# A change to a kernel

A Trainium2 kernel in Tile for eight cores. Each change is traced through the code before it is run; then its result is given, and at the end why.

## The inputs

From the reference program:

~~~python
kernel_name = 'mk_seq_preln_d2_jaxref_r8_b7c2e4'
~~~

The reference program's inputs, by name, type and shape, before any split over the cores:

~~~text
L0_attn_x: bfloat16 [8, 1024, 128]
L0_attn_Wq: bfloat16 [256, 128]
L0_attn_Wkv_down: bfloat16 [64, 128]
L0_attn_Wk_up: bfloat16 [256, 64]
L0_attn_Wv_up: bfloat16 [256, 64]
L0_attn_Wo: bfloat16 [128, 256]
L0_ffn_gate_w: bfloat16 [14, 128]
L0_ffn_w1: bfloat16 [14, 128, 256]
L0_ffn_b1: bfloat16 [14, 256]
L0_ffn_w2: bfloat16 [14, 256, 128]
L0_ffn_b2: bfloat16 [14, 128]
L1_attn_Wq: bfloat16 [128, 128]
L1_attn_Wk: bfloat16 [128, 128]
L1_attn_Wv: bfloat16 [128, 128]
L1_attn_Wo: bfloat16 [128, 128]
L1_ffn_router_w: bfloat16 [8, 128]
L1_ffn_W1: bfloat16 [8, 128, 512]
L1_ffn_b1: bfloat16 [8, 512]
L1_ffn_W2: bfloat16 [8, 512, 128]
L1_ffn_b2: bfloat16 [8, 128]
~~~

## The kernel

This version passes the check below. Lines that stand in the diff are not repeated here, as marked.

~~~python
import math
from concourse import mybir, bass
import concourse.tile as tile
F32 = mybir.dt.float32
BF = mybir.dt.bfloat16
U32 = mybir.dt.uint32
AF = mybir.ActivationFunctionType
ALU = mybir.AluOpType
AX = mybir.AxisListType
ET = mybir.EngineType
GS = 256
NG = 4
TG = GS // 128
CSH = 0.5
def input_shard_spec():
    return {"L0_attn_x": (("core_a", "core_b", "hbm"), None, None)}
class K:
    pass
def kernel(tc, ins, outs):
    nc = tc.nc
    with (
        tc.tile_pool(name="wt", bufs=1) as wt,
        tc.tile_pool(name="sb", bufs=2) as sb,
        tc.tile_pool(name="big", bufs=2, space=bass.MemoryType.PSUM) as pbig,
        tc.tile_pool(name="pod", bufs=1, space=bass.MemoryType.PSUM) as pod,
        tc.tile_pool(name="pacc", bufs=1, space=bass.MemoryType.PSUM) as pacc,
        tc.tile_pool(name="pmisc", bufs=2, space=bass.MemoryType.PSUM) as pmisc,
# ... lines 28 to 107 stand in the diff
        for t in range(n):
# ... lines 109 to 118 stand in the diff
        for s_ in srcs:
            r = s_.shape[0]
            T.transpose(p[:kp, off:off + r], s_, idb[:r, :r])
            off += r
# ... lines 123 to 142 stand in the diff
        V.tensor_copy(xnT[:, cs], p[:, :512])
        p = misc([128, 512])
        T.matmul(p[:64, :], wkdT[:], xnT[:, cs], start=True, stop=True)
# ... lines 146 to 241 stand in the diff
        wT = sb.tile([E, GS], BF, name="wT" + nm, tag="wT" + nm)
# ... lines 243 to 285 stand in the diff
                for c in range(2):
                    T.matmul(hp[:, e, c], W.w1[:, 2 * ep + e, c * 128:(c + 1) * 128], s.n1c[:], start=True, stop=True)
            hh = sb.tile([128, 2, 2, GS], BF, name="hh", tag="hh", bufs=3)
# ... lines 289 to 315 stand in the diff
        qk = sb.tile([128, 2, GS], BF, name="qk", tag="qk")
        V.tensor_scalar(qk[:].rearrange("p a n -> p (a n)"), p[:, :2 * GS], 0.0, 1e-6, ALU.max, ALU.add)
# ... lines 318 to 407 stand in the diff
        with tc.collective(replica_groups=[list(range(8))], shared_outs=[ev[:]], sems=1) as cc:
            (recv,) = cc.sems
            inc = cc.remote_dma_broadcast_einops(ev[:], s.ob[:].rearrange("p t d -> p (t d)"), remote_sem=recv,
                                                 repeat="R p f -> S p R f")
            cc.wait_inc(recv, inc, acquire=[ev[:]])
# ... lines 413 to 445 stand in the diff
~~~

## The check

Each version is built for the chip and then run in the instruction-level simulator with its race detector on. The run must end, and the outputs must be finite and agree with the reference within bounds. A version can fail by a data race, a semaphore race, a deadlock, NaN or inf, wrong values, a read of memory that it has not written, or a refusal by the build. The simulator fills memory that was never written with NaN and refuses most reads of bytes that still belong to an earlier tile. Tile gives a tile its slot at its first write; tiles of one tag take their slots in the order in which the code first writes them, while other ready work may be reordered; a deadlock over slots is found when the kernel is built.

## Change 1, to the kernel above

~~~diff
--- before.py
+++ after.py
@@ -28,80 +28,50 @@
         tc.tile_pool(name="dr", bufs=2, space=bass.MemoryType.DRAM) as dr,
     ):
         body(tc, nc, ins, outs, wt, sb, pbig, pod, pacc, pmisc, dr)
+def weave(main, secs, rate=1):
+    for _ in main:
+        for s in secs:
+            for _ in range(rate):
+                next(s, None)
+def drain(*secs):
+    live = list(secs)
+    while live:
+        live = [s for s in live if next(s, 0) is None]
+def chain(*gens):
+    for g in gens:
+        yield from g
 def body(tc, nc, ins, outs, wt, sb, pbig, pod, pacc, pmisc, dr):
     V, S, G, T, Y = nc.vector, nc.scalar, nc.gpsimd, nc.tensor, nc.sync
-    def misc(shape, dt=F32):
+    def misc(shape=None, dt=F32):
         t = pmisc.tile([128, 512], F32, name="misc", tag="misc")
         return t if dt == F32 else t[:].bitcast(dt)
     x_bf = wt.tile([128, 8, 128], BF, name="x_bf")
     xin = ins["L0_attn_x"][0].rearrange("(t p) d -> p t d", p=128)
     for i in range(2):
         Y.dma_start(out=x_bf[:, 4 * i:4 * i + 4], in_=xin[:, 4 * i:4 * i + 4])
-    def load(name, shape, src, q):
-        t = wt.tile(shape, BF, name=name)
+    def load(name, shape, src, q, pool=None, tag=None):
+        t = (pool or wt).tile(shape, BF, name=name, **({"tag": tag} if tag else {}))
         q.dma_start(out=t[:], in_=src)
         return t
-    wq_n = load("wq_n", [128, 2, 128], ins["L0_attn_Wq"].rearrange("(c m) d -> m c d", m=128), S)
     wkd_n = load("wkd_n", [64, 128], ins["L0_attn_Wkv_down"][:, :], S)
     wku_n = load("wku_n", [128, 2, 64], ins["L0_attn_Wk_up"].rearrange("(c m) r -> m c r", m=128), S)
+    wq_n = load("wq_n", [128, 2, 128], ins["L0_attn_Wq"].rearrange("(c m) d -> m c d", m=128), S)
     wvu_n = load("wvu_n", [128, 2, 64], ins["L0_attn_Wv_up"].rearrange("(c m) r -> m c r", m=128), S)
-    wo_n = load("wo_n", [128, 256], ins["L0_attn_Wo"][:, :], Y)
-    gw_n = load("gw_n", [14, 128], ins["L0_ffn_gate_w"][:, :], Y)
-    w1_n = load("w1_n", [128, 14, 256], ins["L0_ffn_w1"].rearrange("e d f -> d e f"), Y)
-    b1_n = load("b1_n", [1, 3584], ins["L0_ffn_b1"].rearrange("e f -> (e f)").unsqueeze(0), Y)
-    w2_n = load("w2_n", [128, 14, 2, 128], ins["L0_ffn_w2"].rearrange("e (c f) d -> f e c d", f=128), Y)
-    b2_n = load("b2_n", [14, 128], ins["L0_ffn_b2"][:, :], Y)
-    lw_n = {}
-    for nm in ("Wq", "Wk", "Wv", "Wo"):
-        lw_n[nm] = load("l" + nm, [128, 128], ins["L1_attn_" + nm][:, :], Y)
-    rw_n = load("rw_n", [8, 128], ins["L1_ffn_router_w"][:, :], Y)
-    W1_n = load("W1_n", [128, 8, 512], ins["L1_ffn_W1"].rearrange("e d f -> d e f"), Y)
-    B1_n = load("B1_n", [1, 4096], ins["L1_ffn_b1"].rearrange("e f -> (e f)").unsqueeze(0), Y)
-    W2_n = load("W2_n", [128, 8, 4, 128], ins["L1_ffn_W2"].rearrange("e (c f) d -> f e c d", f=128), Y)
-    B2_n = load("B2_n", [8, 128], ins["L1_ffn_b2"][:, :], Y)
     idf = wt.tile([128, 128], F32, name="idf")
     idb = wt.tile([128, 128], BF, name="idb")
-    tri = wt.tile([128, 128], BF, name="tri")
     G.memset(idf[:], 0.0)
     G.affine_select(out=idf[:], in_=idf[:], compare_op=ALU.not_equal, fill=1.0, base=0,
                     pattern=[[-1, 128]], channel_multiplier=1)
     V.tensor_copy(idb[:], idf[:])
-    G.memset(tri[:], 1.0)
-    G.affine_select(out=tri[:], in_=tri[:], compare_op=ALU.is_ge, fill=0.0, base=0,
-                    pattern=[[1, 128]], channel_multiplier=-1)
-    ones = wt.tile([128, 128], BF, name="ones")
-    G.memset(ones[:], 1.0)
-    negc = wt.tile([128, 128], BF, name="negc")
-    G.memset(negc[:], -1.0 / 128.0)
-    posc = wt.tile([1, 128], BF, name="posc")
-    G.memset(posc[:], 1.0 / (128.0 * CSH))
     mhalf = wt.tile([128, 8], F32, name="mhalf")
     G.memset(mhalf[:], -0.5)
-    mone = wt.tile([128, 512], F32, name="mone")
-    G.memset(mone[:], -1.0)
-    ebase = wt.tile([128, 32], F32, name="ebase")
-    G.memset(ebase[:], math.e)
-    iota = wt.tile([128, 16], F32, name="iota")
-    G.iota(iota[:], pattern=[[1, 16]], base=0, channel_multiplier=0, allow_small_or_imprecise_dtypes=True)
-    bd = wt.tile([128, 128], BF, name="bd")
-    bdv = bd[:].rearrange("p (h m) -> p h m", m=8)
-    G.memset(bd[:], 1.0)
-    G.affine_select(out=bdv, in_=bdv, compare_op=ALU.is_ge, fill=0.0, base=0,
-                    pattern=[[-8, 16], [0, 8]], channel_multiplier=1)
-    G.affine_select(out=bdv, in_=bdv, compare_op=ALU.is_ge, fill=0.0, base=7,
-                    pattern=[[8, 16], [0, 8]], channel_multiplier=-1)
-    cvar = wt.tile([128, 4, 128], BF, name="cvar")
-    G.memset(cvar[:], 0.0)
-    cv5 = cvar[:].rearrange("p j (r v m) -> p j r v m", r=4, v=4)
-    for j in range(4):
-        G.memset(cv5[:, j, :, j, :], 1.0)
-    rvar = wt.tile([128, 4], F32, name="rvar")
-    rvb = misc([128, 512], BF)
-    for j in range(4):
-        T.transpose(rvb[:, j * 128:(j + 1) * 128], cvar[:, j], idb[:])
-    V.tensor_copy(rvar[:], rvb.rearrange("p (j c) -> p j c", c=128)[:, 0:4, 0])
-    def ln(x, n, outp, eps=1e-5, eng=None):
-        eng = eng or V
+    hmask = wt.tile([128, 4], F32, name="hmask")
+    G.memset(hmask[:], 1.0)
+    G.affine_select(out=hmask[:], in_=hmask[:], compare_op=ALU.is_ge, fill=0.0, base=0,
+                    pattern=[[-32, 4]], channel_multiplier=1)
+    G.affine_select(out=hmask[:], in_=hmask[:], compare_op=ALU.is_ge, fill=0.0, base=31,
+                    pattern=[[32, 4]], channel_multiplier=-1)
+    def ln(x, n, outp, eps=1e-5):
         st = sb.tile([128, 8, 6], F32, name="st", tag="st")
         mv = sb.tile([128, 8, 2], F32, name="mv", tag="mv")
         rs = sb.tile([128, 8], F32, name="rs", tag="rs")
@@ -109,10 +79,9 @@
             V.bn_stats(st[:, t], x[:, t])
         for t in range(n):
             V.bn_aggr(mv[:, t], st[:, t])
-        G.tensor_scalar(rs[:, :n], mv[:, :n, 1], eps, None, ALU.add)
-        G.tensor_tensor(rs[:, :n], rs[:, :n], mhalf[:, :n], ALU.pow)
+        G.tensor_scalar(rs[:, :n], mv[:, :n, 1], eps, -0.5, ALU.add, ALU.pow)
         for t in range(n):
-            eng.tensor_scalar(outp[:, t], x[:, t], mv[:, t, 0:1], rs[:, t:t + 1], ALU.subtract, ALU.mult)
+            V.tensor_scalar(outp[:, t], x[:, t], mv[:, t, 0:1], rs[:, t:t + 1], ALU.subtract, ALU.mult)
     def transposed(name, srcs, kp, dst_shape, dt=BF, copy=V.tensor_copy):
         p = misc([128, 512], BF)
         off = 0
@@ -123,20 +92,30 @@
         d = wt.tile(dst_shape, dt, name=name)
         copy(d[:], p[:kp, :off])
         return d
-    wqT = transposed("wqT", [wq_n[:, 0], wq_n[:, 1]], 128, [128, 256])
-    wkdT = transposed("wkdT", [wkd_n[:]], 128, [128, 64])
-    wkuT = transposed("wkuT", [wku_n[:, 0], wku_n[:, 1]], 64, [64, 256])
-    wvuT = transposed("wvuT", [wvu_n[:, 0], wvu_n[:, 1]], 64, [64, 256])
     xn = wt.tile([128, 8, 128], BF, name="xn")
     xnT = wt.tile([128, 1024], BF, name="xnT")
     qT = wt.tile([128, 2, 1024], BF, name="qT")
     kT = wt.tile([128, 2, 1024], BF, name="kT")
     latT = wt.tile([64, 1024], BF, name="latT")
-    v0 = wt.tile([128, 8, 256], BF, name="v0")
+    v33 = wt.tile([128, 8, 8, 33], BF, name="v33")
+    rall = wt.tile([128, NG, 2, TG * 4], F32, name="rall")
+    def qmask(g, eng):
+        qm = sb.tile([128, 8, GS], BF, name="qm", tag="qm")
+        for j in range(4):
+            for c in range(2):
+                eng.tensor_scalar(qm[:, 4 * c + j], qT[:, c, g * GS:(g + 1) * GS], hmask[:, j:j + 1], None, ALU.mult)
+        return qm
+    st = [K() for _ in range(NG)]
     for hf in range(2):
-        sl = slice(4 * hf, 4 * hf + 4)
+        ln(x_bf[:, 4 * hf:4 * hf + 4], 4, xn[:, 4 * hf:4 * hf + 4])
+        if hf == 0:
+            wkdT = transposed("wkdT", [wkd_n[:]], 128, [128, 64], copy=S.copy)
+            wkuT = transposed("wkuT", [wku_n[:, 0], wku_n[:, 1]], 64, [64, 256], copy=S.copy)
+            wqT = transposed("wqT", [wq_n[:, 0], wq_n[:, 1]], 128, [128, 256], copy=S.copy)
+            wvuT = transposed("wvuT", [wvu_n[:, 0], wvu_n[:, 1]], 64, [64, 256], copy=S.copy)
+    G.memset(v33[:, :, :, 32:33], 1.0)
+    for hf in range(2):
         cs = slice(512 * hf, 512 * hf + 512)
-        ln(x_bf[:, sl], 4, xn[:, sl])
         p = misc([128, 512], BF)
         for t in range(4):
             T.transpose(p[:, t * 128:(t + 1) * 128], xn[:, 4 * hf + t], idb[:])
@@ -146,96 +125,156 @@
         S.copy(latT[:, cs], p[:64, :])
         for c in range(2):
             p = misc([128, 512])
+            T.matmul(p[:], wqT[:, c * 128:(c + 1) * 128], xnT[:, cs], start=True, stop=True)
+            S.copy(qT[:, c, cs], p[:])
+            p = misc([128, 512])
             T.matmul(p[:], wkuT[:, c * 128:(c + 1) * 128], latT[:, cs], start=True, stop=True)
             V.tensor_copy(kT[:, c, cs], p[:])
-            p = misc([128, 512])
-            T.matmul(p[:], wqT[:, c * 128:(c + 1) * 128], xnT[:, cs], start=True, stop=True)
-            S.copy(qT[:, c, cs], p[:])
-        for tp in range(2):
-            p = misc([128, 512])
-            for u in range(2):
-                t = 4 * hf + 2 * tp + u
-                T.matmul(p[:, u * 256:(u + 1) * 256], latT[:, t * 128:(t + 1) * 128], wvuT[:], start=True, stop=True)
-            V.tensor_copy(v0[:, 4 * hf + 2 * tp:4 * hf + 2 * tp + 2], p[:].rearrange("p (u f) -> p u f", u=2))
+        if hf == 0:
+            st[0].qm = qmask(0, V)
+    def vproj(tp):
+        p = misc([128, 512])
+        for u in range(2):
+            t = 2 * tp + u
+            T.matmul(p[:, u * 256:(u + 1) * 256], latT[:, t * 128:(t + 1) * 128], wvuT[:], start=True, stop=True)
+        V.tensor_copy(v33[:, 2 * tp:2 * tp + 2, :, :32], p[:].rearrange("p (u h m) -> p u h m", u=2, m=32))
+    gate = wt.tile([1, 8], BF, name="gate")
+    w1_n = wt.tile([128, 14, 256], BF, name="w1_n")
+    V.tensor_copy(w1_n[0:1, 0, 0:1], xn[0:1, 0, 0:1])
+    Y.dma_start(out=w1_n[:], in_=ins["L0_ffn_w1"].rearrange("e d f -> d e f"))
+    b1_n = sb.tile([1, 4096], BF, name="b1_n", tag="wb0")
+    Y.dma_start(out=b1_n[:, :3584], in_=ins["L0_ffn_b1"].rearrange("e f -> (e f)").unsqueeze(0))
+    wo_n = load("wo_n", [128, 256], ins["L0_attn_Wo"][:, :], Y)
+    gw_n = load("gw_n", [14, 128], ins["L0_ffn_gate_w"][:, :], Y)
+    w2_n = load("w2_n", [128, 14, 2, 128], ins["L0_ffn_w2"].rearrange("e (c f) d -> f e c d", f=128), Y)
+    b2_n = load("b2_n", [14, 128], ins["L0_ffn_b2"][:, :], Y)
+    lw_n = {}
+    for nm in ("Wq", "Wk", "Wv", "Wo"):
+        lw_n[nm] = load("l" + nm, [128, 128], ins["L1_attn_" + nm][:, :], Y)
+    rw_n = load("rw_n", [8, 128], ins["L1_ffn_router_w"][:, :], Y)
+    W1_n = load("W1_n", [128, 8, 512], ins["L1_ffn_W1"].rearrange("e d f -> d e f"), Y)
+    B1_n = sb.tile([1, 4096], BF, name="B1_n", tag="wb0")
+    Y.dma_start(out=B1_n[:], in_=ins["L1_ffn_b1"].rearrange("e f -> (e f)").unsqueeze(0))
+    W2_n = load("W2_n", [128, 8, 4, 128], ins["L1_ffn_W2"].rearrange("e (c f) d -> f e c d", f=128), Y)
+    B2_n = load("B2_n", [8, 128], ins["L1_ffn_b2"][:, :], Y)
+    tri = wt.tile([128, 128], BF, name="tri")
+    G.memset(tri[:], 1.0)
+    G.affine_select(out=tri[:], in_=tri[:], compare_op=ALU.is_ge, fill=0.0, base=0,
+                    pattern=[[1, 128]], channel_multiplier=-1)
+    negc = wt.tile([128, 128], BF, name="negc")
+    G.memset(negc[:], -1.0 / 128.0)
+    posc = wt.tile([1, 128], BF, name="posc")
+    G.memset(posc[:], 1.0 / (128.0 * CSH))
+    mone = wt.tile([128, 8], F32, name="mone")
+    G.memset(mone[:], -1.0)
+    ebase = wt.tile([128, 32], F32, name="ebase")
+    G.memset(ebase[:], math.e)
+    iota = wt.tile([128, 16], F32, name="iota")
+    G.iota(iota[:], pattern=[[1, 16]], base=0, channel_multiplier=0, allow_small_or_imprecise_dtypes=True)
+    bd9 = wt.tile([128, 16, 9], F32, name="bd9")
+    G.memset(bd9[:], 1.0)
+    G.affine_select(out=bd9[:], in_=bd9[:], compare_op=ALU.is_ge, fill=0.0, base=0,
+                    pattern=[[-8, 16], [0, 9]], channel_multiplier=1)
+    G.affine_select(out=bd9[:], in_=bd9[:], compare_op=ALU.is_ge, fill=0.0, base=7,
+                    pattern=[[8, 16], [0, 9]], channel_multiplier=-1)
+    rvar = wt.tile([128, 4], F32, name="rvar")
+    V.tensor_reduce(rvar[:], bd9[:, :, 0].rearrange("p (r j) -> p j r", j=4), AX.X, ALU.add)
+    lstate = wt.tile([128, 16, 9], F32, name="lstate")
+    G.memset(lstate[:], 0.0)
     W = K()
     def late_weights():
+        for tp in range(1, 4):
+            vproj(tp)
+            yield
         W.woT = transposed("woT", [wo_n[:, 0:128], wo_n[:, 128:256]], 128, [128, 256])
+        yield
         W.gT = transposed("gT", [gw_n[:]], 128, [128, 14], F32)
+        yield
+        W.w1 = w1_n
+        yield from absorb(w1_n, b1_n, 3584)
+    def late_weights2():
         W.lqT = transposed("lqT", [lw_n["Wq"][:]], 128, [128, 128])
         W.lkT = transposed("lkT", [lw_n["Wk"][:]], 128, [128, 128])
+        yield
         W.lkvT = transposed("lkvT", [lw_n["Wk"][:], lw_n["Wv"][:]], 128, [128, 256])
+        yield
         W.loT = transposed("loT", [lw_n["Wo"][:]], 128, [128, 128])
         W.rT = transposed("rT", [rw_n[:]], 128, [128, 8], F32)
-        W.w1, W.W1 = w1_n, W1_n
-        for src, brow, dst, ne in ((w1_n, b1_n, W.w1, 3584), (W1_n, B1_n, W.W1, 4096)):
-            sf = src[:].rearrange("p e f -> p (e f)")
-            df = dst[:].rearrange("p e f -> p (e f)")
-            for o in range(0, ne, 512):
-                p = misc([128, 512])
-                T.matmul(p[:], negc[:], sf[:, o:o + 512], start=True, stop=False)
-                T.matmul(p[:], posc[:], brow[:, o:o + 512], start=False, stop=True)
-                V.tensor_tensor(df[:, o:o + 512], sf[:, o:o + 512], p[:], ALU.add)
+        yield
+        W.W1 = W1_n
+        yield from absorb(W1_n, B1_n, 4096)
+    def absorb(src, brow, ne):
+        sf = src[:].rearrange("p e f -> p (e f)")
+        for o in range(0, ne, 512):
+            p = misc([128, 512])
+            T.matmul(p[:], negc[:], sf[:, o:o + 512], start=True, stop=False)
+            T.matmul(p[:], posc[:], brow[:, o:o + 512], start=False, stop=True)
+            V.tensor_tensor(sf[:, o:o + 512], sf[:, o:o + 512], p[:], ALU.add)
+            yield
     scale = 32 ** -0.5
-    st = [K() for _ in range(NG)]
-    lstate = wt.tile([128, 136], F32, name="lstate")
-    G.memset(lstate[:], 0.0)
     def attention(g):
         s = st[g]
-        s.attnT = sb.tile([128, 2, GS], BF, name="attnT", tag="attnT")
-        q0 = g * GS
-        for pr in range(4):
-            c, r0 = pr // 2, 64 * (pr % 2)
-            od = pod.tile([128, 512], F32, name="od", tag="od")
-            for kp in range(4):
-                sp = pbig.tile([128, 2, 2, GS], F32, name="sp", tag="big")
-                for kk in range(2):
-                    kt = 2 * kp + kk
-                    for h in range(2):
-                        r = r0 + 32 * h
-                        T.matmul(sp[:, h, kk], kT[r:r + 32, c, kt * 128:(kt + 1) * 128],
-                                 qT[r:r + 32, c, q0:q0 + GS], start=True, stop=True)
-                P = sb.tile([128, 2, 2, GS], BF, name="P", tag="P", bufs=4)
+        s.an = sb.tile([128, TG, 8, 32], BF, name="an", tag="an")
+        S.preload_act_table_set("natural_log_exp_and_others")
+        state = K()
+        state.od = None
+        def pv(c, kt, P):
+            if kt == 0:
+                state.od = pod.tile([128, TG, 4, 33], F32, name="od", tag="od")
+            od = state.od
+            for h in range(4):
+                for t in range(TG):
+                    T.matmul(od[:, t, h], P[:, h, t * 128:(t + 1) * 128], v33[:, kt, 4 * c + h],
+                             start=(kt == 0 and h == 0 and t == 0), stop=kt == 7, skip_group_check=True)
+            if kt == 7:
+                r = rall[:, g, c].rearrange("p (t h) -> p t h", h=4)
+                V.reciprocal(r, od[:, :, :, 32])
+                V.tensor_tensor(s.an[:, :, 4 * c:4 * c + 4], od[:, :, :, :32],
+                                r.unsqueeze(3).to_broadcast([128, TG, 4, 32]), ALU.mult)
+        prev = None
+        for c in range(2):
+            for kt in range(8):
+                sp = pbig.tile([128, 4, GS], F32, name="sp", tag="big")
+                for hp in range(2):
+                    T.matmul(sp[:, 2 * hp:2 * hp + 2], kT[:, c, kt * 128:(kt + 1) * 128],
+                             s.qm[:, 4 * c + 2 * hp:4 * c + 2 * hp + 2], start=True, stop=True)
+                P = sb.tile([128, 4, GS], BF, name="P", tag="P", bufs=4)
                 S.activation(P[:], sp[:], AF.Exp, scale=scale)
-                for kk in range(2):
-                    kt = 2 * kp + kk
-                    for h in range(2):
-                        hd = 2 * pr + h
-                        T.matmul(od[32 * h:32 * h + 32, :GS], v0[:, kt, hd * 32:(hd + 1) * 32], P[:, h, kk],
-                                 start=kt == 0, stop=kt == 7)
-                        T.matmul(od[64 + 32 * h:96 + 32 * h, :GS], ones[:, :32], P[:, h, kk],
-                                 start=kt == 0, stop=kt == 7, tile_position=(0, 64 + 32 * h))
-            ds = sb.tile([64, GS], F32, name="ds", tag="ds")
-            V.tensor_copy(ds[:], od[64:128, :GS])
-            G.tensor_tensor(ds[:], ds[:], mone[:64, :GS], ALU.pow)
-            V.tensor_tensor(s.attnT[r0:r0 + 64, c], od[0:64, :GS], ds[:], ALU.mult)
-    def routing(lg, n, E):
+                if prev is not None:
+                    pv(*prev)
+                prev = (c, kt, P)
+                if c == 1 and kt == 3 and g + 1 < NG:
+                    st[g + 1].qm = qmask(g + 1, G)
+                yield
+        pv(*prev)
+    def routing(lg, n):
         mx = sb.tile([128, TG, 8], F32, name="mx", tag="mx")
         ix = sb.tile([128, TG, 8], U32, name="ix", tag="ix")
-        ex = sb.tile([128, TG, E], F32, name="ex", tag="ex%d" % E)
         for t in range(n):
             V.max(mx[:, t], lg[:, t])
+        for t in range(n):
             V.max_index(ix[:, t], mx[:, t], lg[:, t])
-        V.tensor_tensor(ex[:], lg[:], mx[:, :, 0:1].to_broadcast([128, n, E]), ALU.subtract)
-        G.tensor_tensor(ex[:].rearrange("p t e -> p (t e)"), ebase[:, :n * E],
-                        ex[:].rearrange("p t e -> p (t e)"), ALU.pow)
-        return mx, ix, ex
-    def norm_T(x, gT, E, want_c):
+        return mx, ix
+    def norm_T(x, gT, E, res):
         n = sb.tile([128, TG, 128], F32, name="nrm", tag="nrm", bufs=3)
         ln(x, TG, n)
+        yield
         p = misc([128, 512])
         for t in range(TG):
             T.transpose(p[:, t * 128:(t + 1) * 128], n[:, t], idf[:])
         nT = sb.tile([128, GS], F32, name="nT", tag="nT")
         V.tensor_copy(nT[:], p[:, :GS])
-        nc_ = sb.tile([128, GS], BF, name="nTc", tag="nTc", bufs=3)
+        nc_ = sb.tile([128, GS], BF, name="nTc", tag="nTc", bufs=4)
         G.tensor_scalar(nc_[:], nT[:], CSH, None, ALU.add)
+        yield
         p = misc([128, 512])
         for t in range(TG):
             T.matmul(p[:, t * E:(t + 1) * E], nT[:, t * 128:(t + 1) * 128], gT[:], start=True, stop=True)
         lg = sb.tile([128, TG, E], F32, name="lg", tag="lg%d" % E)
         V.tensor_copy(lg[:], p[:, :TG * E].rearrange("p (t e) -> p t e", e=E))
-        return n, nc_, lg
-    def bcast(wsel, E, nm):
+        res.n, res.nc, res.lg = n, nc_, lg
+        yield
+    def bcast(wsel, E, nm, res):
         p = misc([128, 512], BF)
         for t in range(TG):
             T.transpose(p[:E, t * 128:(t + 1) * 128], wsel[:, t], idb[:])
@@ -243,43 +282,72 @@
         V.tensor_copy(wT[:], p[:E, :GS])
         d = dr.tile([E, GS], BF, name="d" + nm, tag="d" + nm)
         Y.dma_start(out=d[:], in_=wT[:])
-        wb = sb.tile([128, E, GS], BF, name="wb" + nm, tag="wb" + nm)
-        Y.dma_start(out=wb[:].rearrange("p e n -> p (e n)"),
+        wb = sb.tile([128, 16 if E == 14 else E, GS], BF, name="wb" + nm, tag="wb" + nm)
+        Y.dma_start(out=wb[:, :E].rearrange("p e n -> p (e n)"),
                     in_=d[:].rearrange("e n -> (e n)").partition_broadcast(128))
-        return wT, wb
+        res.wT, res.wb = wT, wb
     def post(g):
         s = st[g]
+        p = misc([128, 512], BF)
+        for t in range(TG):
+            for c in range(2):
+                T.transpose(p[:, (c * TG + t) * 128:(c * TG + t + 1) * 128],
+                            s.an[:, t, 4 * c:4 * c + 4].rearrange("p h m -> p (h m)"), idb[:])
+        aT = sb.tile([128, 2, GS], BF, name="aT", tag="aT")
+        V.tensor_copy(aT[:], p[:, :2 * GS].rearrange("p (c n) -> p c n", c=2))
+        yield
         p = misc([128, 512])
         for t in range(TG):
             for c in range(2):
-                T.matmul(p[:, t * 128:(t + 1) * 128], s.attnT[:, c, t * 128:(t + 1) * 128],
+                T.matmul(p[:, t * 128:(t + 1) * 128], aT[:, c, t * 128:(t + 1) * 128],
                          W.woT[:, c * 128:(c + 1) * 128], start=c == 0, stop=c == 1)
         s.x1 = sb.tile([128, TG, 128], F32, name="x1", tag="x1")
         V.tensor_tensor(s.x1[:], p[:, :GS].rearrange("p (t d) -> p t d", d=128), x_bf[:, TG * g:TG * g + TG], ALU.add)
-        s.n1, s.n1c, lg = norm_T(s.x1[:], W.gT, 14, True)
-        mx, ix, ex = routing(lg, TG, 14)
+        yield
+        r = K()
+        yield from norm_T(s.x1[:], W.gT, 14, r)
+        s.n1, s.n1c, lg = r.n, r.nc, r.lg
+        mx, ix = routing(lg, TG)
+        ex = sb.tile([128, TG, 14], F32, name="ex", tag="ex")
+        V.tensor_tensor(ex[:], lg[:], mx[:, :, 0:1].to_broadcast([128, TG, 14]), ALU.subtract)
+        yield
         z = sb.tile([128, TG, 4], F32, name="z", tag="z")
+        S.activation(ex[:], ex[:], AF.Exp)
         V.tensor_tensor(z[:, :, 0:1], mx[:, :, 1:2], mx[:, :, 0:1], ALU.subtract)
         G.tensor_tensor(z[:, :, 0:1], ebase[:, :TG].unsqueeze(2), z[:, :, 0:1], ALU.pow)
+        yield
         V.tensor_reduce(z[:, :, 1], ex[:], AX.X, ALU.add)
         V.tensor_scalar(z[:, :, 2:3], z[:, :, 0:1], 1.0, None, ALU.add)
         V.scalar_tensor_tensor(z[:, :, 2:3], z[:, :, 1:2], 1e-10, z[:, :, 2:3], ALU.mult, ALU.max)
-        G.tensor_tensor(z[:, :, 2:3], z[:, :, 2:3], mone[:, :TG].unsqueeze(2), ALU.pow)
+        V.reciprocal(z[:, :, 2], z[:, :, 2])
         V.tensor_tensor(z[:, :, 3:4], z[:, :, 2:3], z[:, :, 0:1], ALU.mult)
         oh = sb.tile([128, 2, TG, 14], F32, name="oh", tag="oh")
         for k in range(2):
             V.tensor_tensor(oh[:, k], iota[:, None, :14].to_broadcast([128, TG, 14]),
                             ix[:, :, k:k + 1].to_broadcast([128, TG, 14]), ALU.is_equal)
+        for k in range(2):
             V.tensor_tensor(oh[:, k], oh[:, k], z[:, :, 2 + k:3 + k].to_broadcast([128, TG, 14]), ALU.mult)
         ws = sb.tile([128, TG, 14], BF, name="ws", tag="ws")
         V.tensor_tensor(ws[:], oh[:, 0], oh[:, 1], ALU.add)
-        s.wT, s.wb = bcast(ws, 14, "0")
+        yield
+        bcast(ws, 14, "0", s)
+        s.wT0, s.wb0 = s.wT, s.wb
+        yield
     def moe0(g):
         s = st[g]
-        acc = pacc.tile([128, 512], F32, name="acc", tag="acc")
-        for t in range(TG):
-            T.matmul(acc[:, t * 128:(t + 1) * 128], s.wT[:, t * 128:(t + 1) * 128], b2_n[:],
+        acc = pod.tile([128, 512], F32, name="acc", tag="od")
+        for t in range(TG):
+            T.matmul(acc[:, t * 128:(t + 1) * 128], s.wT0[:, t * 128:(t + 1) * 128], b2_n[:],
                      start=t == 0, stop=False, skip_group_check=True)
+        prev = None
+        def second(ep, hw):
+            for e in range(2):
+                for c in range(2):
+                    for t in range(TG):
+                        T.matmul(acc[:, t * 128:(t + 1) * 128], hw[:, e, c, t * 128:(t + 1) * 128],
+                                 w2_n[:, 2 * ep + e, c], start=False, stop=(ep == 6 and e == 1 and c == 1),
+                                 skip_group_check=True)
+        q = []
         for ep in range(7):
             hp = pbig.tile([128, 2, 2, GS], F32, name="hp", tag="big")
             for e in range(2):
@@ -289,27 +357,29 @@
             S.activation(hh[:], hp[:], AF.Gelu)
             hw = sb.tile([128, 2, 2, GS], BF, name="hw", tag="hw", bufs=3)
             for e in range(2):
-                V.tensor_tensor(hw[:, e], hh[:, e], s.wb[:, 2 * ep + e:2 * ep + e + 1].to_broadcast([128, 2, GS]), ALU.mult)
-            for e in range(2):
-                for c in range(2):
-                    for t in range(TG):
-                        T.matmul(acc[:, t * 128:(t + 1) * 128], hw[:, e, c, t * 128:(t + 1) * 128],
-                                 w2_n[:, 2 * ep + e, c], start=False, stop=(ep == 6 and e == 1 and c == 1),
-                                 skip_group_check=True)
+                V.tensor_tensor(hw[:, e], hh[:, e], s.wb0[:, 2 * ep + e:2 * ep + e + 1].to_broadcast([128, 2, GS]), ALU.mult)
+            q.append((ep, hw))
+            if len(q) > 2:
+                second(*q.pop(0))
+            yield
+        for a in q:
+            second(*a)
         t1 = sb.tile([128, TG, 128], F32, name="t1", tag="t1")
         V.tensor_tensor(t1[:], acc[:, :GS].rearrange("p (t d) -> p t d", d=128), s.n1[:], ALU.add)
-        G.tensor_scalar(t1[:], t1[:], 100.0, -100.0, ALU.min, ALU.max)
+        V.tensor_scalar(t1[:], t1[:], 100.0, -100.0, ALU.min, ALU.max)
         s.x2 = sb.tile([128, TG, 128], F32, name="x2", tag="x2")
         V.tensor_tensor(s.x2[:], t1[:], s.x1[:], ALU.add)
-    def linattn(g):
+    def linattn(g, pool=None):
         s = st[g]
         n2 = sb.tile([128, TG, 128], BF, name="n2", tag="n2")
         ln(s.x2[:], TG, n2)
+        yield
         p = misc([128, 512], BF)
         for t in range(TG):
             T.transpose(p[:, t * 128:(t + 1) * 128], n2[:, t], idb[:])
         n2T = sb.tile([128, GS], BF, name="n2T", tag="n2T")
         V.tensor_copy(n2T[:], p[:, :GS])
+        yield
         p = misc([128, 512])
         T.matmul(p[:, :GS], W.lqT[:], n2T[:], start=True, stop=True)
         T.matmul(p[:, GS:2 * GS], W.lkT[:], n2T[:], start=True, stop=True)
@@ -318,90 +388,118 @@
         qv = sb.tile([128, TG, 4, 128], BF, name="qv", tag="qv")
         for j in range(4):
             V.tensor_scalar(qv[:, :, j], qk[:, 0].rearrange("p (t n) -> p t n", n=128), rvar[:, j:j + 1], None, ALU.mult)
+        yield
+        kns, vns = [], []
+        for t in range(TG):
+            p = misc([128, 512])
+            T.matmul(p[:, :256], n2T[:, t * 128:(t + 1) * 128], W.lkvT[:], start=True, stop=True)
+            kn = sb.tile([128, 128], BF, name="kn", tag="kn")
+            V.tensor_scalar(kn[:], p[:, 0:128], 0.0, 1e-6, ALU.max, ALU.add)
+            vn = sb.tile([128, 16, 9], BF, name="vn", tag="vn")
+            G.memset(vn[:, :, 8:9], 1.0)
+            V.tensor_copy(vn[:, :, :8], p[:, 128:256].rearrange("p (h m) -> p h m", m=8))
+            kns.append(kn)
+            vns.append(vn)
+        yield
         s.x3 = sb.tile([128, TG, 128], F32, name="x3", tag="x3")
         for t in range(TG):
             ts_ = slice(t * 128, (t + 1) * 128)
+            kn, vn = kns[t], vns[t]
             first = g == 0 and t == 0
             last = g == NG - 1 and t == TG - 1
-            p = misc([128, 512])
-            T.matmul(p[:, :256], n2T[:, ts_], W.lkvT[:], start=True, stop=True)
-            kn = sb.tile([128, 128], BF, name="kn", tag="kn")
-            V.tensor_scalar(kn[:], p[:, 0:128], 0.0, 1e-6, ALU.max, ALU.add)
-            vn = sb.tile([128, 136], BF, name="vn", tag="vn")
-            G.memset(vn[:, 128:136], 1.0)
-            V.tensor_copy(vn[:, :128], p[:, 128:256])
-            vv = sb.tile([128, 4, 128], BF, name="vv", tag="vv")
-            G.tensor_tensor(vv[:], vn[:, None, :128].to_broadcast([128, 4, 128]), cvar[:], ALU.mult)
+            if not first:
+                kvb = sb.tile([128, 16, 9], BF, name="kvb", tag="kvb")
+                G.tensor_tensor(kvb[:], lstate[:], bd9[:], ALU.mult)
             at = sb.tile([128, 4, 4, 128], BF, name="at", tag="at")
             for hf in range(2):
-                sp = pbig.tile([128, 2, 512], F32, name="lsp", tag="big")
                 for u in range(2):
-                    r = 32 * (2 * hf + u)
-                    T.matmul(sp[:, u], qk[r:r + 32, 1, ts_], qv[r:r + 32, t].rearrange("p j n -> p (j n)"),
-                             start=True, stop=True)
-                V.tensor_tensor(at[:, 2 * hf:2 * hf + 2].rearrange("p u j n -> p (u j) n"),
-                                sp[:].rearrange("p u (j n) -> p (u j) n", n=128),
-                                tri[:, None, :].to_broadcast([128, 8, 128]), ALU.mult)
-            op = pacc.tile([128, 2, 256], F32, name="lop", tag="acc")
-            o_ps, d_ps = op[:, 0, :128], op[:, 1, :128]
+                    r = 2 * hf + u
+                    sp = misc()
+                    T.matmul(sp[:], qk[32 * r:32 * r + 32, 1, ts_],
+                             qv[32 * r:32 * r + 32, t].rearrange("p j n -> p (j n)"), start=True, stop=True)
+                    V.tensor_tensor(at[:, r], sp[:].rearrange("p (j n) -> p j n", n=128),
+                                    tri[:, None, :].to_broadcast([128, 4, 128]), ALU.mult)
+                yield
+            if not last:
+                p = misc([128, 512])
+                T.matmul(p[:, :144], kn[:], vn[:].rearrange("p h m -> p (h m)"), start=True, stop=True)
+                V.tensor_tensor(lstate[:].rearrange("p h m -> p (h m)"), lstate[:].rearrange("p h m -> p (h m)"),
+                                p[:, :144], ALU.add)
+            op = (pool or pacc).tile([128, 16, 9], F32, name="lop", tag="od" if pool else "acc")
             if not first:
-                kvb = sb.tile([128, 2, 128], BF, name="kvb", tag="kvb")
-                G.tensor_tensor(kvb[:, 0], lstate[:, :128], bd[:], ALU.mult)
-                G.tensor_scalar(kvb[:, 1], bd[:], lstate[:, 128:129], None, ALU.mult)
-                T.matmul(o_ps, kvb[:, 0], qk[:, 0, ts_], start=True, stop=False, skip_group_check=True)
-                T.matmul(d_ps, kvb[:, 1], qk[:, 0, ts_], start=False, stop=False, skip_group_check=True)
-            for j in range(4):
-                for r in range(4):
-                    rs_ = slice(32 * r, 32 * r + 32)
-                    T.matmul(op[rs_, 0, :128], vv[:, j, rs_], at[:, r, j], start=first and j == 0, stop=j == 3,
-                             skip_group_check=True, tile_position=(0, 32 * r))
-                    T.matmul(op[rs_, 1, :128], cvar[:, j, 0:32], at[:, r, j], start=False, stop=j == 3,
-                             skip_group_check=True, tile_position=(0, 32 * r))
-            dd = sb.tile([128, 128], F32, name="dd", tag="dd")
-            V.tensor_scalar(dd[:], d_ps, 1e-6, None, ALU.add)
-            G.tensor_tensor(dd[:], dd[:], mone[:, :128], ALU.pow)
+                T.matmul(op[:].rearrange("p h m -> p (h m)"), qk[:, 0, ts_], kvb[:].rearrange("p h m -> p (h m)"),
+                         start=True, stop=False, skip_group_check=True)
+            for r in range(4):
+                for j in range(4):
+                    T.matmul(op[:, 4 * r + j], at[:, r, j], vn[:, 4 * r + j], start=first and r == 0 and j == 0,
+                             stop=True, skip_group_check=True)
+            yield
+            dd = sb.tile([128, 16], F32, name="dd", tag="dd")
+            V.tensor_scalar(dd[:], op[:, :, 8], 1e-6, None, ALU.add)
+            V.reciprocal(dd[:], dd[:])
+            on = sb.tile([128, 16, 8], BF, name="on", tag="on")
+            V.tensor_tensor(on[:], op[:, :, :8], dd[:].unsqueeze(2).to_broadcast([128, 16, 8]), ALU.mult)
+            yield
+            p = misc([128, 512], BF)
+            T.transpose(p[:, :128], on[:].rearrange("p h m -> p (h m)"), idb[:])
             oT = sb.tile([128, 128], BF, name="oT", tag="oT")
-            V.tensor_tensor(oT[:], o_ps, dd[:], ALU.mult)
+            V.tensor_copy(oT[:], p[:, :128])
+            yield
             p = misc([128, 512])
             T.matmul(p[:, :128], oT[:], W.loT[:], start=True, stop=True)
             V.tensor_tensor(s.x3[:, t], p[:, :128], s.x2[:, t], ALU.add)
-            if not last:
-                p = misc([128, 512])
-                T.matmul(p[:, :136], kn[:], vn[:], start=True, stop=True)
-                V.tensor_tensor(lstate[:], lstate[:], p[:, :136], ALU.add)
+            yield
     def route1(g):
         s = st[g]
-        s.n3, s.n3c, lg = norm_T(s.x3[:], W.rT, 8, True)
-        mx, ix, ex = routing(lg, TG, 8)
+        r = K()
+        yield from norm_T(s.x3[:], W.rT, 8, r)
+        s.n3c = r.nc
+        mx, ix = routing(r.lg, TG)
         s.oh1 = sb.tile([128, TG, 8], BF, name="oh1", tag="oh1")
         V.tensor_tensor(s.oh1[:], iota[:, None, :8].to_broadcast([128, TG, 8]),
                         ix[:, :, 0:1].to_broadcast([128, TG, 8]), ALU.is_equal)
-        s.mT, s.mb = bcast(s.oh1, 8, "1")
-    def ffn(g):
-        s = st[g]
+        yield
+        bcast(s.oh1, 8, "1", s)
+        s.mT, s.mb = s.wT, s.wb
+        yield
+    def ffn(g, act=3):
+        s = st[g]
+        xm = sb.tile([128, 8, GS], BF, name="xm", tag="xm")
+        for e in range(8):
+            (G if e % 2 else V).tensor_tensor(xm[:, e], s.n3c[:], s.mb[:, e], ALU.mult)
+        yield
         acc = pacc.tile([128, 512], F32, name="acc2", tag="acc")
         for t in range(TG):
             T.matmul(acc[:, t * 128:(t + 1) * 128], s.mT[:, t * 128:(t + 1) * 128], B2_n[:],
                      start=t == 0, stop=False, skip_group_check=True)
-        xm = sb.tile([128, 8, GS], BF, name="xm", tag="xm")
-        for e in range(8):
-            V.tensor_tensor(xm[:, e], s.n3c[:], s.mb[:, e], ALU.mult)
-        for e in range(8):
-            hp = pbig.tile([128, 4, GS], F32, name="hp2", tag="big")
-            for c in range(4):
-                T.matmul(hp[:, c], W.W1[:, e, c * 128:(c + 1) * 128], xm[:, e], start=True, stop=True)
-            hr = sb.tile([128, 4, GS], BF, name="hr", tag="hr", bufs=3)
-            if e % 2 == 0:
-                S.activation(hr[:], hp[:], AF.Relu)
+        def second(i, hr):
+            e, hf = divmod(i, 2)
+            for c in range(2):
+                for t in range(TG):
+                    T.matmul(acc[:, t * 128:(t + 1) * 128], hr[:, c, t * 128:(t + 1) * 128], W2_n[:, e, 2 * hf + c],
+                             start=False, stop=(i == 15 and c == 1), skip_group_check=True)
+        prev = None
+        for i in range(16):
+            e, hf = divmod(i, 2)
+            hp = misc()
+            for c in range(2):
+                o = (2 * hf + c) * 128
+                T.matmul(hp[:, c * GS:(c + 1) * GS], W.W1[:, e, o:o + 128], xm[:, e], start=True, stop=True)
+            hr = sb.tile([128, 2, GS], BF, name="hr", tag="hr", bufs=3)
+            if i % act == act - 1:
+                S.activation(hr[:].rearrange("p c n -> p (c n)"), hp[:], AF.Relu)
             else:
-                V.tensor_scalar(hr[:], hp[:], 0.0, None, ALU.max)
-            for c in range(4):
-                for t in range(TG):
-                    T.matmul(acc[:, t * 128:(t + 1) * 128], hr[:, c, t * 128:(t + 1) * 128], W2_n[:, e, c],
-                             start=False, stop=(e == 7 and c == 3), skip_group_check=True)
+                V.tensor_scalar(hr[:].rearrange("p c n -> p (c n)"), hp[:], 0.0, None, ALU.max)
+            if prev is not None:
+                second(*prev)
+            prev = (i, hr)
+            yield
+        second(*prev)
         ob = wt.tile([128, TG, 128], BF, name="ob%d" % g)
         V.tensor_tensor(ob[:], acc[:, :GS].rearrange("p (t d) -> p t d", d=128), s.x3[:], ALU.add)
         s.ob = ob
+        send(g)
+        yield
     def send(g):
         s = st[g]
         ev = wt.tile([128, 8, GS], BF, name="ev%d" % g)
@@ -413,33 +511,33 @@
         o = outs[0].rearrange("b (t p) d -> p b t d", p=128)
         for b in range(8):
             Y.dma_start(out=o[:, b, TG * g:TG * g + TG], in_=ev[:, b].rearrange("p (t d) -> p t d", d=128))
-    with tc.manual_schedule(engines={ET.Activation}):
-        attention(0)
-        late_weights()
-        attention(1)
-        post(0)
-        moe0(0)
-        linattn(0)
-        attention(2)
-        route1(0)
-        post(1)
-        ffn(0)
-        send(0)
-        moe0(1)
-        linattn(1)
-        attention(3)
-        route1(1)
-        post(2)
-        ffn(1)
-        send(1)
-        moe0(2)
-        linattn(2)
-        route1(2)
-        post(3)
-        ffn(2)
-        send(2)
-        moe0(3)
-        linattn(3)
-        route1(3)
-        ffn(3)
-        send(3)
+    with tc.manual_schedule(engines={ET.Activation, ET.PE, ET.DVE}):
+        vproj(0)
+        lw = late_weights()
+        weave(attention(0), [lw])
+        drain(lw)
+        p0 = post(0)
+        lw2 = late_weights2()
+        weave(attention(1), [p0, lw2])
+        drain(p0, lw2)
+        p1 = post(1)
+        weave(moe0(0), [p1])
+        c0 = chain(linattn(0), route1(0), ffn(0))
+        weave(attention(2), [p1, c0])
+        drain(p1)
+        p2 = post(2)
+        weave(moe0(1), [c0, p2])
+        c1 = chain(linattn(1), route1(1), ffn(1))
+        weave(attention(3), [c0, p2])
+        drain(c0, p2)
+        p3 = post(3)
+        weave(p3, [c1], 2)
+        weave(moe0(2), [c1], 1)
+        weave(moe0(3), [c1], 1)
+        c2 = chain(linattn(2), route1(2))
+        drain(c1, c2)
+        c3 = chain(linattn(3, pod), route1(3))
+        f2 = ffn(2)
+        weave(c3, [f2], 1)
+        drain(f2)
+        drain(ffn(3, 2))
~~~

### Trace

1. Hunks in order.
   - Generator helpers `weave`, `drain`, `chain`. `misc` gets a default shape and `load` gets pool and tag arguments.
   - Constants: `hmask`, `bd9` and a small `mone` come in; `ones`, `bd` and `cvar` go. `rvar` is rebuilt. `ln` uses one fused G instruction.
   - Prologue: `v33`, `rall`, `qmask`, late DMAs; `b1_n` and `B1_n` move to `sb` tag `wb0`.
   - Attention: masked q with K=128, query-major `od` of 33 columns.
   - `post`: transposes of `an`, ACT Exp.
   - `moe0`: `acc` moves to pod tag `od`, with a two-deep queue.
   - `linattn`: 9-column heads, `op` in `acc` or `od`. `ffn`: half experts in `misc`.
   - Schedule: PE and DVE join the manual set; work is woven.

2. PSUM space. `sp` is 4*256*4 = 4096 B, two banks, times 2 = 4. `od` is 2*4*33*4 = 1056 B, one bank. `acc` is one and `misc` two, for 8 of 8. `lop` is 16*9*4 = 576 B. It fits.

3. SBUF. `wt` is near 81 KB, of which `ev` is 16384 B, w1/W1/w2/W2 30720 B and `v33` 4224 B. `sb` is near 107 KB: `wb0` 16384, `qm` 8192, `at` 8192, `xm` 8192, `P` 8192, `hh`+`hw` 12288, `wb1` 8192, the rest small. About 188 KB against roughly 208 KiB closes it.

4. Masks. `hmask[p,j]` is 1 for p-32j>=0 and 31+32j-p>=0, so p//32==j. `bd9` is 1 for p//8==h. With h=4r+j, summing over r gives `rvar[p,j]` = ((p//8)%4==j). The old transpose of `cvar` gave ones at v==j with p=32r+8v+m, which is the same.

5. Attention values. `kT[:, c, ...]` with K=128 times `qm[:, 4c+j]` leaves only head j's 32 rows, so the score equals the old one. The output `sp[:, 2hp:2hp+2]` is 512 fp32, one bank. Are the `od` bits right with one start for 8 regions? `start=(kt == 0 and h == 0 and t == 0)` clears the whole bank. By the Trainium skill on PSUM, a later matmul without the flag overwrites where the bit is clear and adds where it is set. Columns are disjoint and PE is in manual order, so kt=0 overwrites and kt=1..7 adds. Column 32 is the row sum, from `G.memset(v33[:, :, :, 32:33], 1.0)`.

6. Who writes `v33` before `pv`? `vproj(0)` fills tiles 0,1. The secondary fills 2,3 after trip 0, 4,5 after trip 1 and 6,7 after trip 2. `pv` of kt=2 is written in trip 3 and kt=6 in trip 7. All precede. `late_weights` has 3+1+1+7 = 12 steps against 16, and is drained.

7. `qm`: group 0 comes from `qT` columns 0..255 in hf 0. Group g+1 is written at c=1, kt=3 of attention g, needing the slot of g-1, already finished. `an` and `rall` shapes agree: r is [128,2,4] and `od[..., :32]` is [128,2,4,32], the only PSUM input.

8. `post`: column (c*TG+t)*128 read as (c n) with n=256 gives c*256+t*128. Feature 128c+32h+m matches `woT`. The bf16 `misc` has 1024 elements and 512 are used. `z` and `ex` are written before each read.

9. Tag `wb0`, two slots: `b1_n`, `B1_n`, wb(0), wb(1). wb(0) takes the slot of `b1_n`, whose last read is in `lw`, drained before p0 begins. wb(1) takes that of `B1_n`, last read in `lw2`, drained before p1. wb(2) comes after moe0(0), wb(3) after moe0(1). `b1_n[:, :3584]` covers all 7 blocks read. The one-element copy into `w1_n` is overwritten by its later DMA, ordered as write after write.

10. Can woven chains hold too many slots?
    - `x1`: x1(g) and x1(g+1) at most.
    - `nrm` (3): n1(g), n1(g+1), one from route1.
    - `nTc` (4): two n1c and one n3c, within 4.
    - `nT`, `mx`, `ix`: one per chain, two chains.
    - `hw` (3): at ep=2 three are live, then `second` frees the first before ep=3.
    - `kn`, `vn`: two per linattn, and linattns never overlap.
    - `misc`: every one is consumed before a yield.

11. The sharp place is `acc`, one slot, used by `acc2` in ffn and by `op` in linattn. `drain(c1, c2)` runs ffn(1) beside linattn(2). If `op` is written before the last read of `acc2`, PE in manual order would wait for later code. Counting: `post` yields 1+1+3+1+1+1+1 = 9, so `weave(p3, [c1], 2)` gives 18 steps. The two moe0 give 7+7, total 32. c1 is linattn 4+2*6 = 16, route1 5, ffn 1+16+1 = 18, total 39. Step 22 ends xm and step 23+i ends trip i, so after 32 trip i=9 is done. Drain rounds 1..6 do i=10..15, and round 7 does `second`, `ob` and `send`. c2 in rounds 1..4 does ln, n2T, qv, kn/vn; rounds 5 and 6 do `at`; round 7 writes `op`. In round 7 c1 comes first in the list, so `ob` reads `acc2` before `op` is written in code. It closes, by exactly one position.

12. The other accumulator overlaps. moe0 `acc` in `od` never meets attention or another moe0. c0 uses `acc` alone, with linattn then ffn in one chain. c3 passes `pod`, so its `op` takes `od` while f2 holds `acc`. `x2`: x2(3) at the end of moe0(3) needs x2(1) done, and linattn(1) ended at step 16 of 32. `x3`: x3(2) beside x3(1), x3(3) after c1 is done.

13. `linattn` values. `kvb` reads `lstate` in code before the V add, as required for the previous state. The first matmul covers all 144 columns with start, then 16 heads add. For the first block the start is only at r=0, j=0 and the other columns overwrite. Score matmuls of different row tiles each have their own `misc` tile, so the row-tile bank rule holds. `kvb`, masks and vn are all SBUF, legal for G.

14. `ffn`: e=i//2, columns (2hf+c)*128 in W1 and chunk 2hf+c in W2 agree. `act=2` only moves engines. The last stop is at i==15, c==1. `send` is whole within one step and every core runs the same order.

15. Unseen risks: `S.preload_act_table_set` is a new builder call with arguments not checkable here, and `gate` is allocated but never touched. The Trainium skill says exp and ln share the named set, so the name is real. G's fused `ALU.add, ALU.pow` keeps the operators already used there.

16. Weighing: no fault was found. The riskiest access is the first write of `op` in linattn(2) against `acc2` of ffn(1), closed by `drain(c1, c2)` with c1 first in round 7. The forecast is a pass, with residual doubt on the builder call and slots.

Verdict before the run: it passes the check (chance of passing: 83 in 100).

### Result

The version was refused by the build.

~~~text
AssertionError: tensor_scalar on nc.gpsimd: op0=add and op1=pow must each be one of bypass, add, subtract, mult, max, min, is_equal, is_gt, is_ge, is_le, is_lt, the Pool engine's TENSOR_SCALAR op set (neuron-cc: NCC_IXCG966 "Instruction engine check failed (Pool)"; a bit-vector op pair is a Vector-engine-only form there, NCC_IBIR766). not_equal and the bit-vector ops run on nc.vector.tensor_scalar; divide, pow, mod and abs_max on neither engine's tensor_scalar
~~~

## Trying a fix

The message says that a `tensor_scalar` on the Pool engine had op0=add and op1=pow, and that pow is outside that engine's `TENSOR_SCALAR` set; neither engine's `tensor_scalar` takes it. The printed line with this pair is the fused one in `ln`: `G.tensor_scalar(rs[:, :n], mv[:, :n, 1], eps, -0.5, ALU.add, ALU.pow)`. Before the change, `tensor_scalar` did only the add, and `G.tensor_tensor` raised `rs` to the tile `mhalf`. Step 15 took operators used across two instruction forms as legal in one. A repair has to supply the power through a form that takes it. Moving the fused line to `V` would meet the same refusal. `mhalf` is still written with -0.5 and has 8 columns, against an `n` of 4 or 2. The other printed `G.tensor_scalar` calls use add or mult alone, and the other printed pow is `G.tensor_tensor` with `ebase`, so no other line needs mending.

~~~diff
--- before.py
+++ after.py
@@ -80,5 +80,6 @@
         for t in range(n):
             V.bn_aggr(mv[:, t], st[:, t])
-        G.tensor_scalar(rs[:, :n], mv[:, :n, 1], eps, -0.5, ALU.add, ALU.pow)
+        G.tensor_scalar(rs[:, :n], mv[:, :n, 1], eps, None, ALU.add)
+        G.tensor_tensor(rs[:, :n], rs[:, :n], mhalf[:, :n], ALU.pow)
         for t in range(n):
             V.tensor_scalar(outp[:, t], x[:, t], mv[:, t, 0:1], rs[:, t:t + 1], ALU.subtract, ALU.mult)
~~~

The two instructions are those of the passing kernel, so the refused pair is gone and the values stay (variance + eps)^-0.5. No tile or slot is added: `mhalf` is already allocated and filled, and `rs` is rewritten in place, in the same partitions. The refusal came during the build, so later faults may still be hidden: the call of `preload_act_table_set`, a slot deadlock in the woven manual order, or SBUF space. These leave moderate doubt; a pass is expected. Chance of passing: 80 in 100.

The patched version passed the check.

The pass confirms that the refused operator pair was the only fault the check meets, and that the rest of the change builds and runs, woven order included; the patched version was not run on a chip. The patch cures the fault for the check. It gives up only the fusion, bringing back a second Pool instruction per `ln` call, and adds no wait between engines beyond those of the kernel before the change. The code shows no other place to mend.

## Why change 1 failed

The deciding rule is the build's own, given in its message: an operator is judged for one instruction form on one engine, not for the engine alone. No skill page is needed for it. Before the change, `ln` was protected because its Pool `tensor_scalar` did one permitted operation and the power was a separate `tensor_tensor`. Operands, shapes and memory were not the complaint.

On a chip. The build refuses this version, so no program exists and nothing reaches a chip.

The trace in hindsight. Step 15 went wrong: "G's fused `ALU.add, ALU.pow` keeps the operators already used there." The removed lines of `ln` already showed the two operators in two different forms. In the printed code, constant tiles such as `mhalf` and `ebase` feed a `tensor_tensor`, and the fused line left `mhalf` written but unread, a sign that the form had changed.

Step 1 listed the fused instruction, yet no step checked its operator pair against the instruction form, and step 16 found no fault and ranked a slot order as the riskiest access. The counts of step 11 recount correctly: 9 yields in `post`, 32 steps before the drain, 39 in `c1`. Its conclusion about `acc` is consistent with the pass of the patched version. Step 3 gave its SBUF total with roughly a third of it not itemised.

To carry over. When a change fuses two instructions into one `tensor_scalar`, check each operator against the set allowed for that instruction form on that engine. An earlier `tensor_tensor` with `pow` on the same engine is no evidence for `pow` in `tensor_scalar`.
